# Split of the constant-load semaphores, x loaded ahead of adj, reordered prologue, and rounding of x and final normalization moved from VectorE to ScalarE with a GpSimd-computed shift

A Trainium2 kernel in raw Bass, reviewed for correctness before it was run.

## The reference

~~~python
import numpy as np
import jax
import jax.numpy as jnp
def _softmax(x, axis=-1):
    return jax.nn.softmax(x, axis=axis)
def _gelu(x):
    return jax.nn.gelu(x, approximate=True)
def _silu(x):
    return jax.nn.silu(x)
def _sigmoid(x):
    return jax.nn.sigmoid(x)
def _layernorm(x, axis=-1, eps=1e-05):
    m = jnp.mean(x, axis=axis, keepdims=True)
    v = jnp.var(x, axis=axis, keepdims=True)
    return (x - m) / jnp.sqrt(v + eps)
def _scatter_add(tgt, idx, src, axis=0):
    return tgt.at[idx].add(src)
def _segment_sum(src, seg, n):
    return jax.ops.segment_sum(src, seg, n)
kernel_name = 'mk_adj_resnorm_d1_adj_r2_edb0d5'
def setup_inputs(seed: int=0):
    np.random.seed(seed)
    _w = jnp.asarray
    def _rec_inputs():
        import jax
        import jax.numpy as jnp
        _gk = jax.random.key(seed)
        x = -0.0005207 + 1.001 * jax.random.normal(jax.random.fold_in(_gk, 1), (16, 512, 128), jnp.float32)
        _w = (1.0 + jnp.arange(512, dtype=jnp.float32)) ** (-0.5)
        _w = _w / _w.mean()
        _pij = jnp.clip(0.00390625 * _w[:, None] * _w[None, :], 0.0, 1.0)
        _a = jax.random.uniform(jax.random.fold_in(_gk, 2), (16, 512, 512)) < _pij
        _a = jnp.logical_or(_a, jnp.swapaxes(_a, -1, -2))
        _a = jnp.logical_or(_a, jnp.eye(512, dtype=bool))
        _af = _a.astype(jnp.float32)
        _af = _af * jax.random.uniform(jax.random.fold_in(_gk, 3), (16, 512, 512), jnp.float32, 0.05, 1)
        adj = _af
        return (x, adj)
    x, adj = _rec_inputs()
    def _L0_gnn_setup():
        import jax, jax.numpy as jnp
        import numpy as np
        B, N, F = (8, 512, 128)
        OUT, REL = (128, 16)
        NADJ = 7
        key = jax.random.key(seed)
        k0, k1, k2, k3, k4 = jax.random.split(key, 5)
        features = jax.random.normal(k0, (B, N, F), dtype=jnp.float32)
        A1 = jax.random.uniform(k1, (B, N, N), dtype=jnp.float32)
        A2 = jax.random.uniform(k2, (B, N, N), dtype=jnp.float32)
        W = jax.random.normal(k3, (NADJ, F + REL, OUT), dtype=jnp.float32) * 0.05
        W_edges = jnp.ones((NADJ, REL), dtype=jnp.float32)
        b = jax.random.uniform(k4, (N, OUT), dtype=jnp.float32, minval=-0.05, maxval=0.05)
        return {'features': features, 'A1': A1, 'A2': A2, 'W': W, 'W_edges': W_edges, 'b': b}
    _L0_gnn_all = _L0_gnn_setup()
    _L0_gnn_in = {k: v for k, v in _L0_gnn_all.items() if k in ('W', 'W_edges', 'b')}
    del _L0_gnn_all
    return {'x': x, 'adj': adj, 'L0_gnn_W': _L0_gnn_in['W'], 'L0_gnn_W_edges': _L0_gnn_in['W_edges'], 'L0_gnn_b': _L0_gnn_in['b']}
def reference(x, adj, L0_gnn_W, L0_gnn_W_edges, L0_gnn_b):
    import jax
    import jax.numpy as jnp
    def _L0_gnn_ref(features, A1, A2, W, W_edges, b):
        import jax, jax.numpy as jnp
        import numpy as np
        B, N, F = (8, 512, 128)
        OUT, REL = (128, 16)
        NADJ = 7
        eye = jnp.zeros_like(A1) + jnp.eye(N, dtype=A1.dtype)
        shifted = jnp.roll(eye, 1, axis=0)
        A_fwd = [A1, A2, shifted]
        A_list = A_fwd + [jnp.swapaxes(a, 1, 2) for a in A_fwd]
        A_list.append(eye)
        A = jnp.stack(A_list, axis=0)
        HW = jnp.einsum('bnf,rfo->rbno', features, W[:, :F]) + jnp.einsum('rd,rdo->ro', W_edges, W[:, F:])[:, None, None, :]
        AHW = jnp.einsum('rbnm,rbmo->rbno', A, HW)
        out = jnp.max(AHW, axis=0) + b
        return out
    x = _layernorm(x + _L0_gnn_ref(x, adj, adj, L0_gnn_W, L0_gnn_W_edges, L0_gnn_b), axis=-1)
    return x
_drawn_inputs = setup_inputs
def setup_inputs(seed=0):
    import zlib
    import numpy as np
    out = dict(_drawn_inputs(seed))
    spreads = {'L0_gnn_W_edges': (1.0, 0.2)}
    factors = {}
    for name, (base, spread) in spreads.items():
        noise = np.random.default_rng([zlib.crc32(name.encode()), seed]).standard_normal(out[name].shape)
        drawn = base * np.exp(spread * noise) if base else spread * noise
        out[name] = jnp.asarray(drawn.astype(out[name].dtype))
    for name, factor in factors.items():
        out[name] = (out[name] * factor).astype(out[name].dtype)
    return out
~~~

## The kernel before

This version passed the check below.

~~~python
from contextlib import ExitStack
import concourse.bass as bass
from concourse import mybir
F32 = mybir.dt.float32
F32R = mybir.dt.float32r
ACT = mybir.ActivationFunctionType
ALU = mybir.AluOpType
P = 128
ROWS = 24
EPS = 1e-5
X_RELS, Z_RELS, Y_RELS = (2, 5, 6), (3, 4), (0, 1)
RELS = X_RELS + Z_RELS + Y_RELS
OUTER = Y_RELS + Z_RELS
def graph_layer(nc, x, adj, W, W_edges, b, ident_in, chunk_in, lo_rows_in, side_in, out):
    GRAPHS, NODES, FEAT = x.shape
    N_REL, K_ALL, OUT = W.shape
    EDGE = K_ALL - FEAT
    C = NODES // P
    NR = len(RELS)
    assert FEAT == P and OUT == P and NODES == 512 and GRAPHS % 2 == 0
    x_d = x.rearrange("g (j p) f -> g p j f", p=P)
    adj_d = adj.rearrange("g (j p) m -> g p j m", p=P)
    out_d = out.rearrange("g (j p) f -> g p j f", p=P)
    ctx = ExitStack()
    with ctx:
        def sb(name, shape, dt=F32):
            return ctx.enter_context(nc.sbuf_tensor(name, shape, dt))
        def bank(name):
            return ctx.enter_context(nc.psum_tensor(name, [P, 512], F32))
        def sem(name):
            return ctx.enter_context(nc.semaphore(name))
        ident = sb("ident", [P, P])
        chunk_mask = sb("chunk_mask", [P, C])
        lo_rows = sb("lo_rows", [P, 1])
        side_mask = sb("side_mask", [EDGE, 2, P])
        w = sb("w", [P, N_REL, OUT])
        w_hi = sb("w_hi", [P, N_REL, OUT], F32R)
        w_lo = sb("w_lo", [P, N_REL, OUT], F32R)
        w_edge = sb("w_edge", [EDGE, N_REL, OUT])
        edges = sb("edges", [EDGE, N_REL])
        edge_lhs = sb("edge_lhs", [EDGE, len(OUTER), P])
        c_hi = sb("c_hi", [P, len(OUTER), OUT], F32R)
        c_rows = sb("c_rows", [P, len(OUTER), OUT], F32R)
        c_col = sb("c_col", [P, len(X_RELS)])
        bias = sb("bias", [P, C, OUT])
        eps = sb("eps", [P, C])
        neg_half = sb("neg_half", [P, C])
        zeros = sb("zeros", [P, 2 * C])
        a = [sb(f"a{n}", [P, C, NODES]) for n in range(2)]
        a_hi = [sb(f"a_hi{n}", [P, C, NODES], F32R) for n in range(2)]
        a_lo = [sb(f"a_lo{n}", [P, C, NODES], F32R) for n in range(2)]
        at_hi = [sb(f"at_hi{n}", [P, C, NODES], F32R) for n in range(2)]
        at_lo = [sb(f"at_lo{n}", [P, C, NODES], F32R) for n in range(2)]
        xs = [sb(f"xs{n}", [P, C, FEAT]) for n in range(2)]
        x_hi = [sb(f"x_hi{n}", [P, C, FEAT], F32R) for n in range(2)]
        x_lo = [sb(f"x_lo{n}", [P, C, FEAT], F32R) for n in range(2)]
        xt_hi = [sb(f"xt_hi{n}", [P, NODES], F32R) for n in range(2)]
        xt_lo = [sb(f"xt_lo{n}", [P, NODES], F32R) for n in range(2)]
        xb = [sb(f"xb{n}", [P, C, FEAT]) for n in range(2)]
        sums = [sb(f"sums{n}", [P, 2 * C]) for n in range(2)]
        sum_parts = [sb(f"sum_parts{n}", [P, P]) for n in range(2)]
        o = [sb(f"o{n}", [P, C, OUT]) for n in range(2)]
        sums_hi = sb("sums_hi", [P, 2 * C], F32R)
        sum_rows = sb("sum_rows", [P, NODES], F32R)
        zt_hi = sb("zt_hi", [P, NODES], F32R)
        zt_lo = sb("zt_lo", [P, NODES], F32R)
        yt_hi = sb("yt_hi", [P, NODES], F32R)
        yt_lo = sb("yt_lo", [P, NODES], F32R)
        best = sb("best", [P, NODES])
        t = sb("t", [P, C, OUT])
        stats = sb("stats", [P, C, 6])
        mean_var = sb("mean_var", [P, C, 2])
        var_eps = sb("var_eps", [P, C])
        rstd = sb("rstd", [P, C])
        at_ps = [bank("at_ps0"), bank("at_ps1")]
        z_ps, y_ps = bank("z_ps"), bank("y_ps")
        rel_ps = [bank(f"rel_ps{n}") for n in range(3)]
        misc_ps = bank("misc_ps")
        consts_in = sem("consts_in")
        x_in = [sem("x_in0"), sem("x_in1")]
        a_in = [sem("a_in0"), sem("a_in1")]
        stored = [sem("stored0"), sem("stored1")]
        w_hi_done = sem("w_hi_done")
        w_lo_done = sem("w_lo_done")
        pads_zero = sem("pads_zero")
        edge_lhs_done = sem("edge_lhs_done")
        c_mm = sem("c_mm")
        c_hi_done = sem("c_hi_done")
        c_done = sem("c_done")
        a_hi_done = sem("a_hi_done")
        a_lo_done = sem("a_lo_done")
        at_tr = sem("at_tr")
        at_hi_done = sem("at_hi_done")
        at_lo_done = sem("at_lo_done")
        x_hi_done = sem("x_hi_done")
        x_lo_done = sem("x_lo_done")
        xb_done = sem("xb_done")
        xt_tr = sem("xt_tr")
        xt_hi_done = sem("xt_hi_done")
        xt_lo_done = sem("xt_lo_done")
        sums_hi_done = sem("sums_hi_done")
        parts_done = sem("parts_done")
        sums_tr = sem("sums_tr")
        sum_rows_done = sem("sum_rows_done")
        z_mm = sem("z_mm")
        zt_hi_done = sem("zt_hi_done")
        zt_lo_done = sem("zt_lo_done")
        y_mm = sem("y_mm")
        yt_hi_done = sem("yt_hi_done")
        yt_lo_done = sem("yt_lo_done")
        rel_mm = sem("rel_mm")
        first_done = sem("first_done")
        max_done = sem("max_done")
        back_tr = sem("back_tr")
        t_done = sem("t_done")
        stats_done = sem("stats_done")
        mean_done = sem("mean_done")
        var_done = sem("var_done")
        rstd_done = sem("rstd_done")
        o_done = sem("o_done")
        block = ctx.enter_context(nc.Block())
        def after(eng, s, value):
            if not isinstance(value, int) or value > 0:
                eng.wait_ge(s, value)
        def graphs(eng, step):
            step(0, 0, True, False)
            with eng.Fori(0, GRAPHS // 2 - 1) as h:
                step(h, 1, True, True)
                step(h + 1, 0, True, True)
            step(GRAPHS // 2 - 1, 1, False, True)
        def following(half, odd):
            return (half + 1, 0) if odd else (half, 1)
        @block.sync
        def _(sp):
            def load(half, odd, graph):
                after(sp, a_lo_done, C * (graph - 1))
                after(sp, at_tr, C * (graph - 1))
                sp.dma_start(a[odd][:], adj_d[graph]).then_inc(a_in[odd], 16)
                after(sp, x_lo_done, graph - 1)
                after(sp, xt_tr, graph - 1)
                after(sp, xb_done, graph - 1)
                sp.dma_start(xs[odd][:], x_d[graph]).then_inc(x_in[odd], 16)
            def store(half, odd, graph):
                after(sp, o_done, C * (graph + 1))
                sp.dma_start(out_d[graph], o[odd][:]).then_inc(stored[odd], 16)
            sp.dma_start(ident[:], ident_in).then_inc(consts_in, 16)
            load(0, 0, 0)
            sp.dma_start(chunk_mask[:], chunk_in).then_inc(consts_in, 16)
            sp.dma_start(lo_rows[:], lo_rows_in).then_inc(consts_in, 16)
            sp.dma_start(side_mask[:], side_in).then_inc(consts_in, 16)
            sp.dma_start(w[:], W[:, 0:FEAT, :].rearrange("r f o -> f r o")).then_inc(consts_in, 16)
            sp.dma_start(w_edge[:], W[:, FEAT:K_ALL, :].rearrange("r d o -> d r o")).then_inc(consts_in, 16)
            with nc.allow_non_contiguous_dma(reason="112 numbers"):
                sp.dma_start(edges[:], W_edges.rearrange("r d -> d r")).then_inc(consts_in, 16)
            sp.dma_start(bias[:], b.rearrange("(j p) o -> p j o", p=P)).then_inc(consts_in, 16)
            load(0, 1, 1)
            load(1, 0, 2)
            with sp.Fori(0, GRAPHS // 2 - 2) as h:
                load(h + 1, 1, 2 * h + 3)
                store(h, 0, 2 * h)
                load(h + 2, 0, 2 * h + 4)
                store(h, 1, 2 * h + 1)
            last = GRAPHS // 2 - 1
            load(last, 1, 2 * last + 1)
            for graph in range(2 * last - 2, GRAPHS):
                store(graph // 2, graph % 2, graph)
            for s in stored:
                sp.wait_ge(s, 16 * (GRAPHS // 2))
        @block.scalar
        def _(act):
            def split_a(half, odd, j):
                g = 2 * half + odd
                if j == 0:
                    act.wait_ge(a_in[odd], 16 * (half + 1))
                    after(act, z_mm, g - 1)
                    after(act, parts_done, 2 * (g - 1))
                act.activation(a_hi[odd][:, j, :], a[odd][:, j, :], ACT.Copy,
                               accum_out=sums[odd][:, j:j + 1]).then_inc(a_hi_done, 1)
            def split_at(half, odd, k):
                g = 2 * half + odd
                act.wait_ge(at_tr, C * g + k + 1)
                act.activation(at_hi[odd][:, k, :], at_ps[k % 2][:], ACT.Copy,
                               accum_out=sums[odd][:, C + k:C + k + 1]).then_inc(at_hi_done, 1)
            def split_xt(half, odd):
                act.wait_ge(xt_tr, 2 * half + odd + 1)
                act.activation(xt_hi[odd][:], misc_ps[:], ACT.Copy).then_inc(xt_hi_done, 1)
            act.wait_ge(consts_in, 8 * 16)
            act.activation(w_hi[:], w[:], ACT.Copy).then_inc(w_hi_done, 1)
            for j in range(C):
                split_a(0, 0, j)
                split_at(0, 0, j)
            split_xt(0, 0)
            def step(half, odd, early, late):
                g = 2 * half + odd
                nxt = following(half, odd)
                if early:
                    split_a(*nxt, 0)
                    split_at(*nxt, 0)
                    split_a(*nxt, 1)
                    split_at(*nxt, 1)
                    split_a(*nxt, 2)
                act.wait_ge(z_mm, g + 1)
                act.activation(zt_hi[:], z_ps[:], ACT.Copy).then_inc(zt_hi_done, 1)
                if early:
                    split_a(*nxt, 3)
                    split_at(*nxt, 2)
                    split_at(*nxt, 3)
                act.wait_ge(y_mm, g + 1)
                act.activation(yt_hi[:], y_ps[:], ACT.Copy).then_inc(yt_hi_done, 1)
                act.wait_ge(rel_mm, NR * g + 1)
                if not late:
                    act.wait_ge(c_done, 2)
                act.activation(best[:], rel_ps[0][:], ACT.Identity, bias=c_col[:, 0:1]).then_inc(first_done, 1)
                if early:
                    split_xt(*nxt)
            graphs(act, step)
        @block.vector
        def _(dve):
            def split_at(half, odd, k):
                g = 2 * half + odd
                dve.wait_ge(at_hi_done, C * g + k + 1)
                dve.tensor_tensor(at_lo[odd][:, k, :], at_ps[k % 2][:], at_hi[odd][:, k, :].bitcast(F32),
                                  ALU.subtract).then_inc(at_lo_done, 1)
            def round_x(half, odd):
                g = 2 * half + odd
                dve.wait_ge(x_in[odd], 16 * (half + 1))
                after(dve, y_mm, g - 1)
                dve.tensor_copy(x_hi[odd][:], xs[odd][:]).then_inc(x_hi_done, 1)
            def split_xt(half, odd):
                dve.wait_ge(xt_hi_done, 2 * half + odd + 1)
                dve.tensor_tensor(xt_lo[odd][:], misc_ps[:], xt_hi[odd][:].bitcast(F32),
                                  ALU.subtract).then_inc(xt_lo_done, 1)
            for n in range(2):
                dve.memset(sum_parts[n][:], 0.0).then_inc(pads_zero, 1)
            dve.memset(eps[:], EPS).then_inc(pads_zero, 1)
            dve.memset(neg_half[:], -0.5).then_inc(pads_zero, 1)
            dve.memset(zeros[:], 0.0).then_inc(pads_zero, 1)
            round_x(0, 0)
            dve.wait_ge(consts_in, 8 * 16)
            for n, r in enumerate(OUTER):
                dve.tensor_scalar(edge_lhs[:, n, :], side_mask[:, 0 if r in Y_RELS else 1, :], edges[:, r:r + 1],
                                  None, ALU.mult).then_inc(edge_lhs_done, 1)
            for k in range(C):
                split_at(0, 0, k)
            split_xt(0, 0)
            dve.wait_ge(w_hi_done, 1)
            dve.tensor_tensor(w_lo[:], w[:], w_hi[:].bitcast(F32), ALU.subtract).then_inc(w_lo_done, 1)
            dve.wait_ge(c_mm, 1)
            dve.tensor_copy(c_hi[:], rel_ps[0][:]).then_inc(c_hi_done, 1)
            dve.tensor_copy(c_col[:], rel_ps[1][:, 0:len(X_RELS)]).then_inc(c_done, 1)
            dve.wait_ge(c_hi_done, 1)
            dve.scalar_tensor_tensor(out=c_rows[:], in0=c_hi[:].bitcast(F32), scalar=lo_rows[:],
                                     in1=rel_ps[0][:].rearrange("p (r o) -> p r o", o=OUT),
                                     op0=ALU.mult, op1=ALU.add).then_inc(c_done, 1)
            def take_max(g, q):
                dve.wait_ge(rel_mm, NR * g + q + 1)
                if q == 1:
                    dve.wait_ge(first_done, g + 1)
                else:
                    dve.wait_ge(max_done, (NR - 1) * g + q - 1)
                ps = rel_ps[q % 3][:]
                if q < len(X_RELS):
                    op = dve.scalar_tensor_tensor(out=best[:], in0=ps, scalar=c_col[:, q:q + 1], in1=best[:],
                                                  op0=ALU.add, op1=ALU.max)
                else:
                    op = dve.tensor_tensor(best[:], ps, best[:], ALU.max)
                op.then_inc(max_done, 1)
            def add_residual(g):
                odd = g[1]
                g = 2 * g[0] + g[1]
                dve.wait_ge(back_tr, g + 1)
                dve.wait_ge(xb_done, g + 1)
                after(dve, o_done, C * g)
                dve.tensor_tensor(t[:], misc_ps[:].rearrange("p (j f) -> p j f", j=C), xb[odd][:],
                                  ALU.add).then_inc(t_done, 1)
                dve.wait_ge(t_done, g + 1)
                after(dve, mean_done, C * g)
                for j in range(C):
                    dve.bn_stats(stats[:, j, :], t[:, j, :]).then_inc(stats_done, 1)
            def wait_stats(half, odd):
                g = 2 * half + odd
                dve.wait_ge(stats_done, C * (g + 1))
                after(dve, var_done, g)
                after(dve, o_done, C * g)
            def mean_and_variance():
                for j in range(C):
                    dve.bn_aggr(mean_var[:, j, :], stats[:, j, :]).then_inc(mean_done, 1)
            def normalize(half, odd):
                g = 2 * half + odd
                dve.wait_ge(rstd_done, g + 1)
                after(dve, stored[odd], 16 * half)
                for j in range(C):
                    dve.tensor_scalar(o[odd][:, j, :], t[:, j, :], mean_var[:, j, 0:1], rstd[:, j:j + 1],
                                      ALU.subtract, ALU.mult).then_inc(o_done, 1)
            def step(half, odd, early, late):
                g = 2 * half + odd
                nxt = following(half, odd)
                prev = (half, 0) if odd else (half - 1, 1)
                dve.wait_ge(sums_tr, g + 1)
                after(dve, rel_mm, NR * g)
                dve.tensor_tensor(sum_rows[:].rearrange("p (j n) -> p j n", j=C),
                                  misc_ps[:, 0:P].rearrange("p (a n) -> p a n", a=1).to_broadcast([P, C, P]),
                                  chunk_mask[:].rearrange("p (j a) -> p j a", a=1).to_broadcast([P, C, P]),
                                  ALU.mult).then_inc(sum_rows_done, 1)
                if early:
                    round_x(*nxt)
                    split_at(*nxt, 0)
                    split_at(*nxt, 1)
                if late:
                    add_residual(prev)
                if late:
                    wait_stats(*prev)
                dve.wait_ge(zt_hi_done, g + 1)
                dve.tensor_tensor(zt_lo[:], z_ps[:], zt_hi[:].bitcast(F32), ALU.subtract).then_inc(zt_lo_done, 1)
                if late:
                    mean_and_variance()
                if early:
                    split_at(*nxt, 2)
                    split_at(*nxt, 3)
                dve.wait_ge(yt_hi_done, g + 1)
                dve.tensor_tensor(yt_lo[:], y_ps[:], yt_hi[:].bitcast(F32), ALU.subtract).then_inc(yt_lo_done, 1)
                take_max(g, 1)
                if early:
                    split_xt(*nxt)
                take_max(g, 2)
                if late:
                    normalize(*prev)
                for q in range(3, NR):
                    take_max(g, q)
            graphs(dve, step)
            add_residual((GRAPHS // 2 - 1, 1))
            wait_stats(GRAPHS // 2 - 1, 1)
            mean_and_variance()
            normalize(GRAPHS // 2 - 1, 1)
        @block.gpsimd
        def _(pool):
            def split_a(half, odd, j):
                g = 2 * half + odd
                pool.wait_ge(a_hi_done, C * g + j + 1)
                if j == 0:
                    after(pool, z_mm, g - 1)
                pool.tensor_tensor(a_lo[odd][:, j, :], a[odd][:, j, :], a_hi[odd][:, j, :].bitcast(F32),
                                   ALU.subtract).then_inc(a_lo_done, 1)
            def split_x(half, odd):
                g = 2 * half + odd
                pool.wait_ge(x_hi_done, g + 1)
                after(pool, y_mm, g - 1)
                pool.tensor_tensor(x_lo[odd][:], xs[odd][:], x_hi[odd][:].bitcast(F32),
                                   ALU.subtract).then_inc(x_lo_done, 1)
            def split_sums(half, odd):
                g = 2 * half + odd
                n = 2 * C
                pool.wait_ge(a_hi_done, C * (g + 1))
                pool.wait_ge(at_hi_done, C * (g + 1))
                after(pool, parts_done, 2 * g)
                after(pool, sums_tr, g - 1)
                pool.tensor_tensor(sums_hi[:], sums[odd][:], zeros[:], ALU.add).then_inc(sums_hi_done, 1)
                pool.wait_ge(sums_hi_done, g + 1)
                parts = sum_parts[odd][:, 0:4 * n].rearrange("p (b a n) -> p b a n", b=2, n=n)
                pool.tensor_tensor(parts[:, 0, 1, :], sums[odd][:], sums_hi[:].bitcast(F32),
                                   ALU.subtract).then_inc(parts_done, 1)
                pool.tensor_copy(parts[:, :, 0, :],
                                 sums_hi[:].bitcast(F32).rearrange("p (a n) -> p a n", a=1).to_broadcast([P, 2, n])
                                 ).then_inc(parts_done, 1)
            def add_bias(half, odd):
                g = 2 * half + odd
                pool.wait_ge(x_in[odd], 16 * (half + 1))
                after(pool, t_done, g - 1)
                pool.tensor_tensor(xb[odd][:], xs[odd][:], bias[:], ALU.add).then_inc(xb_done, 1)
            def inverse_deviation(half, odd):
                g = 2 * half + odd
                pool.wait_ge(mean_done, C * (g + 1))
                pool.tensor_tensor(var_eps[:], mean_var[:, :, 1], eps[:], ALU.add).then_inc(var_done, 1)
                pool.wait_ge(var_done, g + 1)
                after(pool, o_done, C * g)
                pool.tensor_tensor(rstd[:], var_eps[:], neg_half[:], ALU.pow).then_inc(rstd_done, 1)
            for j in range(C):
                split_a(0, 0, j)
            split_x(0, 0)
            pool.wait_ge(pads_zero, 5)
            split_sums(0, 0)
            pool.wait_ge(consts_in, 8 * 16)
            add_bias(0, 0)
            def step(half, odd, early, late):
                nxt = following(half, odd)
                prev = (half, 0) if odd else (half - 1, 1)
                if early:
                    for j in range(C - 1):
                        split_a(*nxt, j)
                if late:
                    inverse_deviation(*prev)
                if early:
                    split_a(*nxt, C - 1)
                    split_x(*nxt)
                    split_sums(*nxt)
                    add_bias(*nxt)
            graphs(pool, step)
            inverse_deviation(GRAPHS // 2 - 1, 1)
        @block.tensor
        def _(pe):
            def transpose_a(half, odd, k):
                g = 2 * half + odd
                if k == 0:
                    pe.wait_ge(a_in[odd], 16 * (half + 1))
                after(pe, at_lo_done, C * g + k - 1)
                for j in range(C):
                    op = pe.transpose(at_ps[k % 2][:, j * P:(j + 1) * P], a[odd][:, j, k * P:(k + 1) * P], ident[:])
                op.then_inc(at_tr, 1)
            def transpose_x(half, odd):
                g = 2 * half + odd
                pe.wait_ge(x_in[odd], 16 * (half + 1))
                after(pe, t_done, g - 1)
                for j in range(C):
                    op = pe.transpose(misc_ps[:, j * P:(j + 1) * P], xs[odd][:, j, :], ident[:])
                op.then_inc(xt_tr, 1)
            def transpose_back(g):
                pe.wait_ge(max_done, (NR - 1) * (g + 1))
                for j in range(C):
                    op = pe.transpose(misc_ps[:, j * P:(j + 1) * P], best[:, j * P:(j + 1) * P], ident[:])
                op.then_inc(back_tr, 1)
            def product(ps, w_parts, v_parts, start, stop):
                (wh, wl), (vh, vl) = w_parts, v_parts
                pe.matmul(ps, wh, vh, start=start, stop=False)
                pe.matmul(ps, wh, vl, start=False, stop=False)
                return pe.matmul(ps, wl, vh, start=False, stop=stop)
            pe.wait_ge(consts_in, 8 * 16)
            for k in range(C):
                transpose_a(0, 0, k)
            transpose_x(0, 0)
            pe.wait_ge(edge_lhs_done, len(OUTER))
            for n, r in enumerate(OUTER):
                pe.matmul(rel_ps[0][:, n * OUT:(n + 1) * OUT], edge_lhs[:, n, :], w_edge[:, r, :],
                          start=True, stop=True)
            for n, r in enumerate(X_RELS):
                op = pe.matmul(rel_ps[1][:, n:n + 1], w_edge[:, r, :], edges[:, r:r + 1], start=True, stop=True)
            op.then_inc(c_mm, 1)
            def step(half, odd, early, late):
                g = 2 * half + odd
                nxt = following(half, odd)
                pe.wait_ge(x_lo_done, g + 1)
                after(pe, zt_lo_done, g)
                for j in range(C):
                    pe.wait_ge(a_lo_done, C * g + j + 1)
                    op = product(z_ps[:], (x_hi[odd][:, j, :], x_lo[odd][:, j, :]),
                                 (a_hi[odd][:, j, :], a_lo[odd][:, j, :]), j == 0, j == C - 1)
                    if j == C - 1:
                        op.then_inc(z_mm, 1)
                    if j == 0:
                        pe.wait_ge(parts_done, 2 * (g + 1))
                        pe.wait_ge(xt_lo_done, g + 1)
                        pe.transpose(misc_ps[:, 0:P], sum_parts[odd][:], ident[:]).then_inc(sums_tr, 1)
                    if early and j % 2:
                        transpose_a(*nxt, j // 2)
                pe.wait_ge(sum_rows_done, g + 1)
                if late:
                    transpose_back(g - 1)
                after(pe, yt_lo_done, g)
                for k in range(C):
                    pe.wait_ge(at_lo_done, C * g + k + 1)
                    op = product(y_ps[:], (x_hi[odd][:, k, :], x_lo[odd][:, k, :]),
                                 (at_hi[odd][:, k, :], at_lo[odd][:, k, :]), k == 0, k == C - 1)
                    if k == C - 1:
                        op.then_inc(y_mm, 1)
                    if early and k % 2:
                        transpose_a(*nxt, 2 + k // 2)
                if not late:
                    pe.wait_ge(w_lo_done, 1)
                    pe.wait_ge(c_done, 2)
                for q, r in enumerate(RELS):
                    if q == 0:
                        after(pe, max_done, (NR - 1) * g)
                    elif q == 3:
                        pe.wait_ge(first_done, g + 1)
                    elif q > 3:
                        pe.wait_ge(max_done, (NR - 1) * g + q - 3)
                    if r in X_RELS:
                        v_parts = (xt_hi[odd][:], xt_lo[odd][:])
                    elif r in Z_RELS:
                        pe.wait_ge(zt_lo_done, g + 1)
                        v_parts = (zt_hi[:], zt_lo[:])
                    else:
                        pe.wait_ge(yt_lo_done, g + 1)
                        v_parts = (yt_hi[:], yt_lo[:])
                    ps = rel_ps[q % 3][:]
                    op = product(ps, (w_hi[:, r, :], w_lo[:, r, :]), v_parts, True, r in X_RELS)
                    if r in OUTER:
                        op = pe.matmul(ps, c_rows[:, OUTER.index(r), :], sum_rows[:], start=False, stop=True)
                    op.then_inc(rel_mm, 1)
                    if early and q == 1:
                        transpose_x(*nxt)
            graphs(pe, step)
            transpose_back(GRAPHS - 1)
def kernel(x, adj, L0_gnn_W, L0_gnn_W_edges, L0_gnn_b):
    import numpy as np
    import concourse.bacc as bacc
    from concourse.bass_utils import run_bass_kernel_spmd
    row = np.arange(P)
    used = row < ROWS
    arrays = {
        "x": x, "adj": adj, "w": L0_gnn_W, "w_edges": L0_gnn_W_edges, "b": L0_gnn_b,
        "ident": np.eye(P, dtype=np.float32),
        "chunk": (used[:, None] & (row[:, None] % 4 == np.arange(4))).astype(np.float32),
        "lo_rows": -(used & (row // 8 == 2)).astype(np.float32)[:, None],
        "side": np.broadcast_to(used & (row // 4 % 2 == np.arange(2)[:, None]), (16, 2, P)).astype(np.float32),
    }
    arrays = {f"in_{k}_dram": np.ascontiguousarray(v) for k, v in arrays.items()}
    nc = bacc.Bacc("TRN2", target_bir_lowering=False, num_devices=1)
    args = [nc.dram_tensor(k, v.shape, mybir.dt.from_np(v.dtype), kind="ExternalInput").ap()
            for k, v in arrays.items()]
    out = nc.dram_tensor("out_dram", x.shape, F32, kind="ExternalOutput").ap()
    graph_layer(nc, *args, out)
    r = run_bass_kernel_spmd(nc, [arrays], core_ids=[0])
    return r.results[0]["out_dram"]
~~~

## The change

The change shortens the start of the kernel and takes work off VectorE. The identity and W get semaphores of their own, and x is loaded before adj, so transposes and rounding can begin before the remaining constants land. ScalarE now rounds x to its high part. ScalarE also applies the layer norm as `Identity(t * rstd + shift)`, with GpSimd preparing `shift = -mean * rstd` beside `rstd`.

~~~diff
--- before.py
+++ after.py
@@ -10,9 +10,9 @@
 EPS = 1e-5
 X_RELS, Z_RELS, Y_RELS = (2, 5, 6), (3, 4), (0, 1)
 RELS = X_RELS + Z_RELS + Y_RELS
 OUTER = Y_RELS + Z_RELS
-def graph_layer(nc, x, adj, W, W_edges, b, ident_in, chunk_in, lo_rows_in, side_in, out):
+def graph_layer(nc, x, adj, W, W_edges, b, ident_d, chunk_d, lo_rows_d, side_d, out):
     GRAPHS, NODES, FEAT = x.shape
     N_REL, K_ALL, OUT = W.shape
     EDGE = K_ALL - FEAT
     C = NODES // P
@@ -71,12 +71,16 @@
         stats = sb("stats", [P, C, 6])
         mean_var = sb("mean_var", [P, C, 2])
         var_eps = sb("var_eps", [P, C])
         rstd = sb("rstd", [P, C])
+        neg_mean = sb("neg_mean", [P, C])
+        shift = sb("shift", [P, C])
         at_ps = [bank("at_ps0"), bank("at_ps1")]
         z_ps, y_ps = bank("z_ps"), bank("y_ps")
         rel_ps = [bank(f"rel_ps{n}") for n in range(3)]
         misc_ps = bank("misc_ps")
+        ident_in = sem("ident_in")
+        w_in = sem("w_in")
         consts_in = sem("consts_in")
         x_in = [sem("x_in0"), sem("x_in1")]
         a_in = [sem("a_in0"), sem("a_in1")]
         stored = [sem("stored0"), sem("stored1")]
@@ -132,24 +136,24 @@
             return (half + 1, 0) if odd else (half, 1)
         @block.sync
         def _(sp):
             def load(half, odd, graph):
-                after(sp, a_lo_done, C * (graph - 1))
-                after(sp, at_tr, C * (graph - 1))
-                sp.dma_start(a[odd][:], adj_d[graph]).then_inc(a_in[odd], 16)
                 after(sp, x_lo_done, graph - 1)
                 after(sp, xt_tr, graph - 1)
                 after(sp, xb_done, graph - 1)
                 sp.dma_start(xs[odd][:], x_d[graph]).then_inc(x_in[odd], 16)
+                after(sp, a_lo_done, C * (graph - 1))
+                after(sp, at_tr, C * (graph - 1))
+                sp.dma_start(a[odd][:], adj_d[graph]).then_inc(a_in[odd], 16)
             def store(half, odd, graph):
                 after(sp, o_done, C * (graph + 1))
                 sp.dma_start(out_d[graph], o[odd][:]).then_inc(stored[odd], 16)
-            sp.dma_start(ident[:], ident_in).then_inc(consts_in, 16)
+            sp.dma_start(ident[:], ident_d).then_inc(ident_in, 16)
             load(0, 0, 0)
-            sp.dma_start(chunk_mask[:], chunk_in).then_inc(consts_in, 16)
-            sp.dma_start(lo_rows[:], lo_rows_in).then_inc(consts_in, 16)
-            sp.dma_start(side_mask[:], side_in).then_inc(consts_in, 16)
-            sp.dma_start(w[:], W[:, 0:FEAT, :].rearrange("r f o -> f r o")).then_inc(consts_in, 16)
+            sp.dma_start(w[:], W[:, 0:FEAT, :].rearrange("r f o -> f r o")).then_inc(w_in, 16)
+            sp.dma_start(chunk_mask[:], chunk_d).then_inc(consts_in, 16)
+            sp.dma_start(lo_rows[:], lo_rows_d).then_inc(consts_in, 16)
+            sp.dma_start(side_mask[:], side_d).then_inc(consts_in, 16)
             sp.dma_start(w_edge[:], W[:, FEAT:K_ALL, :].rearrange("r d o -> d r o")).then_inc(consts_in, 16)
             with nc.allow_non_contiguous_dma(reason="112 numbers"):
                 sp.dma_start(edges[:], W_edges.rearrange("r d -> d r")).then_inc(consts_in, 16)
             sp.dma_start(bias[:], b.rearrange("(j p) o -> p j o", p=P)).then_inc(consts_in, 16)
@@ -183,20 +187,34 @@
                                accum_out=sums[odd][:, C + k:C + k + 1]).then_inc(at_hi_done, 1)
             def split_xt(half, odd):
                 act.wait_ge(xt_tr, 2 * half + odd + 1)
                 act.activation(xt_hi[odd][:], misc_ps[:], ACT.Copy).then_inc(xt_hi_done, 1)
-            act.wait_ge(consts_in, 8 * 16)
-            act.activation(w_hi[:], w[:], ACT.Copy).then_inc(w_hi_done, 1)
+            def round_x(half, odd):
+                act.wait_ge(x_in[odd], 16 * (half + 1))
+                after(act, y_mm, 2 * half + odd - 1)
+                act.activation(x_hi[odd][:], xs[odd][:], ACT.Copy).then_inc(x_hi_done, 1)
+            def normalize(half, odd):
+                g = 2 * half + odd
+                act.wait_ge(rstd_done, 2 * (g + 1))
+                after(act, stored[odd], 16 * half)
+                for j in range(C):
+                    act.activation(o[odd][:, j, :], t[:, j, :], ACT.Identity, bias=shift[:, j:j + 1],
+                                   scale=rstd[:, j:j + 1]).then_inc(o_done, 1)
+            round_x(0, 0)
+            split_xt(0, 0)
             for j in range(C):
                 split_a(0, 0, j)
                 split_at(0, 0, j)
-            split_xt(0, 0)
+            act.wait_ge(w_in, 16)
+            act.activation(w_hi[:], w[:], ACT.Copy).then_inc(w_hi_done, 1)
             def step(half, odd, early, late):
                 g = 2 * half + odd
                 nxt = following(half, odd)
+                prev = (half, 0) if odd else (half - 1, 1)
                 if early:
                     split_a(*nxt, 0)
                     split_at(*nxt, 0)
+                    round_x(*nxt)
                     split_a(*nxt, 1)
                     split_at(*nxt, 1)
                     split_a(*nxt, 2)
                 act.wait_ge(z_mm, g + 1)
@@ -210,23 +228,21 @@
                 act.wait_ge(rel_mm, NR * g + 1)
                 if not late:
                     act.wait_ge(c_done, 2)
                 act.activation(best[:], rel_ps[0][:], ACT.Identity, bias=c_col[:, 0:1]).then_inc(first_done, 1)
+                if late:
+                    normalize(*prev)
                 if early:
                     split_xt(*nxt)
             graphs(act, step)
+            normalize(GRAPHS // 2 - 1, 1)
         @block.vector
         def _(dve):
             def split_at(half, odd, k):
                 g = 2 * half + odd
                 dve.wait_ge(at_hi_done, C * g + k + 1)
                 dve.tensor_tensor(at_lo[odd][:, k, :], at_ps[k % 2][:], at_hi[odd][:, k, :].bitcast(F32),
                                   ALU.subtract).then_inc(at_lo_done, 1)
-            def round_x(half, odd):
-                g = 2 * half + odd
-                dve.wait_ge(x_in[odd], 16 * (half + 1))
-                after(dve, y_mm, g - 1)
-                dve.tensor_copy(x_hi[odd][:], xs[odd][:]).then_inc(x_hi_done, 1)
             def split_xt(half, odd):
                 dve.wait_ge(xt_hi_done, 2 * half + odd + 1)
                 dve.tensor_tensor(xt_lo[odd][:], misc_ps[:], xt_hi[odd][:].bitcast(F32),
                                   ALU.subtract).then_inc(xt_lo_done, 1)
@@ -234,16 +250,15 @@
                 dve.memset(sum_parts[n][:], 0.0).then_inc(pads_zero, 1)
             dve.memset(eps[:], EPS).then_inc(pads_zero, 1)
             dve.memset(neg_half[:], -0.5).then_inc(pads_zero, 1)
             dve.memset(zeros[:], 0.0).then_inc(pads_zero, 1)
-            round_x(0, 0)
-            dve.wait_ge(consts_in, 8 * 16)
+            split_xt(0, 0)
+            for k in range(C):
+                split_at(0, 0, k)
+            dve.wait_ge(consts_in, 6 * 16)
             for n, r in enumerate(OUTER):
                 dve.tensor_scalar(edge_lhs[:, n, :], side_mask[:, 0 if r in Y_RELS else 1, :], edges[:, r:r + 1],
                                   None, ALU.mult).then_inc(edge_lhs_done, 1)
-            for k in range(C):
-                split_at(0, 0, k)
-            split_xt(0, 0)
             dve.wait_ge(w_hi_done, 1)
             dve.tensor_tensor(w_lo[:], w[:], w_hi[:].bitcast(F32), ALU.subtract).then_inc(w_lo_done, 1)
             dve.wait_ge(c_mm, 1)
             dve.tensor_copy(c_hi[:], rel_ps[0][:]).then_inc(c_hi_done, 1)
@@ -279,20 +294,12 @@
                     dve.bn_stats(stats[:, j, :], t[:, j, :]).then_inc(stats_done, 1)
             def wait_stats(half, odd):
                 g = 2 * half + odd
                 dve.wait_ge(stats_done, C * (g + 1))
-                after(dve, var_done, g)
-                after(dve, o_done, C * g)
+                after(dve, var_done, 2 * g)
             def mean_and_variance():
                 for j in range(C):
                     dve.bn_aggr(mean_var[:, j, :], stats[:, j, :]).then_inc(mean_done, 1)
-            def normalize(half, odd):
-                g = 2 * half + odd
-                dve.wait_ge(rstd_done, g + 1)
-                after(dve, stored[odd], 16 * half)
-                for j in range(C):
-                    dve.tensor_scalar(o[odd][:, j, :], t[:, j, :], mean_var[:, j, 0:1], rstd[:, j:j + 1],
-                                      ALU.subtract, ALU.mult).then_inc(o_done, 1)
             def step(half, odd, early, late):
                 g = 2 * half + odd
                 nxt = following(half, odd)
                 prev = (half, 0) if odd else (half - 1, 1)
@@ -302,9 +309,8 @@
                                   misc_ps[:, 0:P].rearrange("p (a n) -> p a n", a=1).to_broadcast([P, C, P]),
                                   chunk_mask[:].rearrange("p (j a) -> p j a", a=1).to_broadcast([P, C, P]),
                                   ALU.mult).then_inc(sum_rows_done, 1)
                 if early:
-                    round_x(*nxt)
                     split_at(*nxt, 0)
                     split_at(*nxt, 1)
                 if late:
                     add_residual(prev)
@@ -322,17 +328,14 @@
                 take_max(g, 1)
                 if early:
                     split_xt(*nxt)
                 take_max(g, 2)
-                if late:
-                    normalize(*prev)
                 for q in range(3, NR):
                     take_max(g, q)
             graphs(dve, step)
             add_residual((GRAPHS // 2 - 1, 1))
             wait_stats(GRAPHS // 2 - 1, 1)
             mean_and_variance()
-            normalize(GRAPHS // 2 - 1, 1)
         @block.gpsimd
         def _(pool):
             def split_a(half, odd, j):
                 g = 2 * half + odd
@@ -369,18 +372,21 @@
                 pool.tensor_tensor(xb[odd][:], xs[odd][:], bias[:], ALU.add).then_inc(xb_done, 1)
             def inverse_deviation(half, odd):
                 g = 2 * half + odd
                 pool.wait_ge(mean_done, C * (g + 1))
+                pool.tensor_tensor(neg_mean[:], zeros[:, 0:C], mean_var[:, :, 0], ALU.subtract).then_inc(var_done, 1)
                 pool.tensor_tensor(var_eps[:], mean_var[:, :, 1], eps[:], ALU.add).then_inc(var_done, 1)
-                pool.wait_ge(var_done, g + 1)
+                pool.wait_ge(var_done, 2 * (g + 1))
                 after(pool, o_done, C * g)
                 pool.tensor_tensor(rstd[:], var_eps[:], neg_half[:], ALU.pow).then_inc(rstd_done, 1)
+                pool.wait_ge(rstd_done, 2 * g + 1)
+                pool.tensor_tensor(shift[:], neg_mean[:], rstd[:], ALU.mult).then_inc(rstd_done, 1)
             for j in range(C):
                 split_a(0, 0, j)
             split_x(0, 0)
             pool.wait_ge(pads_zero, 5)
             split_sums(0, 0)
-            pool.wait_ge(consts_in, 8 * 16)
+            pool.wait_ge(consts_in, 6 * 16)
             add_bias(0, 0)
             def step(half, odd, early, late):
                 nxt = following(half, odd)
                 prev = (half, 0) if odd else (half - 1, 1)
@@ -422,12 +428,13 @@
                 (wh, wl), (vh, vl) = w_parts, v_parts
                 pe.matmul(ps, wh, vh, start=start, stop=False)
                 pe.matmul(ps, wh, vl, start=False, stop=False)
                 return pe.matmul(ps, wl, vh, start=False, stop=stop)
-            pe.wait_ge(consts_in, 8 * 16)
+            pe.wait_ge(ident_in, 16)
+            transpose_x(0, 0)
             for k in range(C):
                 transpose_a(0, 0, k)
-            transpose_x(0, 0)
+            pe.wait_ge(consts_in, 6 * 16)
             pe.wait_ge(edge_lhs_done, len(OUTER))
             for n, r in enumerate(OUTER):
                 pe.matmul(rel_ps[0][:, n * OUT:(n + 1) * OUT], edge_lhs[:, n, :], w_edge[:, r, :],
                           start=True, stop=True)
~~~

## The check

The check is the build for the chip, then a run in the instruction-level simulator with its race detector on. The run must end, and the outputs must be finite and agree with the reference within bounds. The ways it can end:

A. it passes
B. a data race: two accesses to the same memory (SBUF, PSUM or DRAM) that nothing orders, a PSUM bank conflict among them
C. a semaphore race: a wait that different increments can meet, or an increment or clear that is not ordered with a wait and can change what the wait sees
D. deadlock or hang: instructions wait on each other for ever, whether the build finds the cycle, the simulator stops, or the run times out
E. NaN or inf turns up in an output or on the way
F. wrong values: finite, but they differ from the reference by more than the check allows
G. a read of memory that was never written or still holds another tile's data, or an access out of bounds
H. the build refuses the kernel: no space, an operand or instruction that the hardware rules do not allow, or a check of the builder such as low-precision accumulation
I. the chip stops the program with an error

## The review, before the run

**Constant loads.** Six DMAs remain on `consts_in`: chunk_mask, lo_rows, side_mask, w_edge, edges and bias. All three waits ask for `6 * 16`, the full total.
- `ident` is read only by PE, after `pe.wait_ge(ident_in, 16)`.
- `w` is read by ScalarE after `w_in`, and by VectorE after `w_hi_done`, which follows that wait.
- PE reads `w_hi` and `w_lo` after `w_lo_done`.

**Prologue order.** PE waits for `ident_in` and `x_in`, then raises `xt_tr`. ScalarE runs `round_x`, `split_xt`, then the a/at splits. VectorE starts with `split_xt`, needing `xt_hi_done` 1, then `split_at`, which frees `at_ps` for k = 2 and 3. PE then needs `edge_lhs_done`, VectorE needs `w_hi_done`, then `c_mm`. No edge points backwards.

**`x_hi` on ScalarE.** `x_hi_done` now has one producer, ScalarE, and reaches g+1 for graph g.
- WAR: for graph g+1, `after(act, y_mm, ...)` waits for g, so PE has finished the z and y products of graph g-1.
- PE had itself waited for `x_lo_done` g, so GpSimd's read of the old `x_hi` is covered too.
- `xs` is refilled after `x_lo_done`, `xt_tr` and `xb_done`. ScalarE's read is covered through `x_hi_done` and then `x_lo_done`.

**VectorE's lost `y_mm` wait.** The old `round_x` on VectorE also happened to order `at_lo` reuse. VectorE still waits for `sums_tr` g+1 and `rel_mm` `NR * g` at the head of each step. Both follow the y products of graph g-1 on PE, so `at_lo[nxt]` is free.

**Statistics counts.** `var_done` now rises by two per graph. The waits are `2 * (g + 1)` on GpSimd and `2 * g` in `wait_stats`. `mean_var` has only GpSimd as reader, so dropping the `o_done` wait there is sound. `rstd_done` rises to 2g+1 (`rstd`), then 2g+2 (`shift`). GpSimd waits for the first and ScalarE for the second. The last graph gives 32 on both sides.

**Reuse of the small tiles**, the doubtful area:
- `rstd` and `shift` for graph g are written after `after(pool, o_done, C * g)`, so ScalarE has finished graph g-1.
- `var_eps` for g follows GpSimd's own `rstd_done` wait in graph g-1.
- `neg_mean` for g against the `shift` read of g-1 has no direct wait. The chain is `shift(g-1)`, `rstd_done` 2g, `normalize(g-1)`, `o_done` 4g, then `after(dve, o_done, C * g)` in `add_residual(g)`. It continues through stats and `mean_done` 4(g+1) to GpSimd. It is closed.
- `t` is overwritten after the same `o_done` wait, now a cross-engine one.
- `o[odd]` is overwritten after `stored[odd]` reaches `16 * half`.

**Liveness in a step.** `normalize(prev)` on ScalarE sits before `split_xt(nxt)`. It needs GpSimd's `inverse_deviation(prev)`, which needs VectorE's `mean_and_variance`. That precedes `take_max(g, 1)` and VectorE's wait in `split_xt(nxt)`. PE can reach q = 4 without anything behind that point.

The new x-then-a load order does not block. Load G needs only work from step G-3, and a(G) is first used in step G-1. A store on SP never holds a load that its own step needs.

**PSUM.** `misc_ps` still goes xt, sums, back, next xt. The guards are `xt_lo_done`, `sum_rows_done` and `t_done`. `rel_ps` and `at_ps` handoffs are unchanged.

**Operands and numerics.** The Trainium skill's "ScalarE: Activation LUTs" allows both bias and scale as `[128,1]` operands. Copy into float32r was already used for `a_hi`, and `x_lo` absorbs any rounding. `t * rstd - mean * rstd` loses little in fp32, since mean is not huge against deviation. `zeros[:, 0:C]` is set before GpSimd passes `pads_zero` 5. The two new SBUF tiles hold 32 bytes per partition.

The least trusted place is the long chain protecting `neg_mean`; it holds on every trip, and the first has no earlier reader.

Chances: A 0.91, B 0.03, C 0.01, D 0.02, E 0.003, F 0.01, G 0.005, H 0.01, I 0.002.

Forecast: A

## The result

The version passed the check.

## Which parts matter

Each of these was run through the same check:

- the change without its part at lines 217 to 245 (from `@block.vector`) of the kernel before: failed with a data race ("RaceCondition: Single-core race (core 0) / WRITE(x_hi0) without proper synchronization with prior op WRITE(x_hi0) which is DVE instruction #6, but this WRITE is only synchronized with DVE instructions through #0. / Prior Instruction I-347 : DVE TensorCopy wait:S[x_in0]>=16 out=[dt.float32r@x_hi0_set:[[512, 128], [1, 512]]] in=[dt.float32@xs0_set:[[512, 128], [1, 512]]]  update:S[x_hi_done]++1")

## Why

**One writer for `x_hi`.** Rounding of x now sits only on ScalarE: `act.activation(x_hi[odd][:], xs[odd][:], ACT.Copy).then_inc(x_hi_done, 1)`.
- Before graph G overwrites the buffer of G-2, `after(act, y_mm, 2 * half + odd - 1)` waits for G-1, so PE's z and y products of G-2 have ended.
- PE had waited for `x_lo_done` before those products, so GpSimd's read of the old `x_hi` has ended too.
- `xs` is refilled only after `x_lo_done`, which GpSimd raises after waiting for `x_hi_done`. That covers ScalarE's read.

The left-out run shows one thing this move depends on. Without the part at lines 217 to 245, VectorE keeps its prologue `round_x(0, 0)`, while ScalarE also rounds. The tool then reports "WRITE(x_hi0) without proper synchronization with prior op WRITE(x_hi0)". That variant also keeps VectorE's wait for `8 * 16`, which six increments of 16 cannot meet. The race was what the tool reported; the hang by itself was not run.

**Constant counts.** Six DMAs raise `consts_in`, to 96, and all three waits ask for `6 * 16`. `ident` and `w` have `ident_in` and `w_in`. The DRAM argument `ident_in` became `ident_d`, and its siblings were renamed alike; the local `ident_in` is now a semaphore. Under the old name, the DMA source would have been that semaphore (not run).

**Prologue order.** ScalarE and VectorE both moved `split_xt(0, 0)` ahead of the `split_at` calls. Suppose ScalarE had kept it last.
- VectorE's first wait would be `xt_hi_done` 1, ahead of all its `split_at` calls.
- ScalarE would raise it only after `split_at(0, 0, 2)`, which needs `at_tr` 3.
- PE's `transpose_a` with k = 2 needs `at_lo_done` 1, which VectorE raises only behind its first wait.

That would be a deadlock (not run).

**Two increments per graph.** `var_done` and `rstd_done` now rise by two for each graph.
- GpSimd waits for `2 * (g + 1)` on `var_done`, then `2 * g + 1` on `rstd_done` before `shift`. ScalarE waits for `2 * (g + 1)`.
- With 16 graphs, both counters end at 32.
- Had ScalarE kept `g + 1`, it could have read `shift` too early. For graph 0, the first increment means only that `rstd` is written (not run).

**Tiles now read by another engine.**
- `t` for graph g is written after `after(dve, o_done, C * g)`, so ScalarE's normalization of g-1 has ended.
- `rstd` and `shift` follow `after(pool, o_done, C * g)`.
- `mean_var` is now read by GpSimd alone, so `after(dve, var_done, 2 * g)` is enough.
- `neg_mean` has no direct guard. `shift` of g-1 raises `rstd_done` to 2g, normalization of g-1 raises `o_done` to 4g, `add_residual` of g waits for that, and `mean_done` 4(g+1) brings it back to GpSimd.

**Liveness in a step.** ScalarE's `normalize(*prev)` precedes its `split_xt(*nxt)`. It needs `mean_and_variance`, which VectorE runs ahead of its own `split_xt(*nxt)`. The `stored` wait of step g concerns graph g-3. SP's preceding load of graph g needs only work up to step g-3.

**Numerics.** `t * rstd + shift` equals `(t - mean) * rstd` up to rounding. The pass shows it within bounds; it does not show the margin. Only one part was left out in a run, so the other guards are argued from the code.

## On a chip

The simulator pass does not show that moving work to ScalarE and splitting the loads saves any time; nothing shown measures that. Nor does anything shown test on a chip how a ScalarE Copy rounds into float32r, though `a_hi` already relied on the same write before the change.

## The review in hindsight

The forecast of A was right. The step "`x_hi_done` now has one producer, ScalarE" is the one that the left-out run bears on: with VectorE's part left out, a second write to `x_hi0` that nothing orders with the first is reported as a race. The counts for `consts_in`, `var_done` and `rstd_done` were worked out with numbers, and the chain for `neg_mean` was followed to its end.

Two places were thinner. The review never mentions that the new semaphore `ident_in` takes the name of a former DRAM argument, so that argument could not keep its name. It also says "mean is not huge against deviation" without a number, so its numerical argument rested on plausibility until the run.

## What to carry to other kernels

When work moves from one engine to another, check that the old engine's call is gone everywhere, the prologue included. A leftover second writer that nothing orders with the first races, as the left-out run showed. Whatever order came from the old engine's own waits and program order is lost as well, so check each tile the moved instruction reads or writes for a semaphore path from its last writer (and, if it writes the tile, from its last readers) and to its next readers and writer, and recount every wait where a semaphore gains or loses increments. For a semaphore raised by several DMAs in flight together, wait for the full total, because the Trainium skill's page "DMA: Bandwidth & Descriptors" says intermediate values do not tell which bytes have landed.
